# A change to a kernel

A Trainium2 kernel in raw Bass. Each change is traced through the code before it is run; then its result is given, and at the end why.

## The inputs

From the reference program:

~~~python
kernel_name = 'mk_seq_preln_d2_jaxref_r4_1acac3'
~~~

The reference program's inputs, by name, type and shape:

~~~text
L0_attn_x: float32 [4, 2048, 256]
L0_attn_ln1_w: float32 [256]
L0_attn_mu_r: float32 [256]
L0_attn_mu_k: float32 [256]
L0_attn_mu_v: float32 [256]
L0_attn_mu_w: float32 [256]
L0_attn_mu_g: float32 [256]
L0_attn_Wr: float32 [256, 256]
L0_attn_Wk: float32 [256, 256]
L0_attn_Wv: float32 [256, 256]
L0_attn_Wg: float32 [256, 256]
L0_attn_Wo: float32 [256, 256]
L0_attn_w0: float32 [256]
L0_attn_wA: float32 [256, 64]
L0_attn_wB: float32 [64, 256]
L0_attn_u: float32 [16, 16]
L0_attn_gn_w: float32 [16, 16]
L0_attn_gn_b: float32 [16, 16]
L0_attn_ln2_w: float32 [256]
L0_attn_ffn_w1: float32 [256, 1024]
L0_attn_ffn_w2: float32 [1024, 256]
L0_ffn_shared_up: float32 [2, 128, 256]
L0_ffn_shared_down: float32 [2, 256, 128]
L0_ffn_routed_up: float32 [16, 128, 256]
L0_ffn_routed_down: float32 [16, 256, 128]
L0_ffn_router_w: float32 [16, 256]
L1_attn_W_in: float32 [1024, 256]
L1_attn_W_conv: float32 [512, 1, 4]
L1_attn_b_conv: float32 [512]
L1_attn_W_x: float32 [32, 512]
L1_attn_W_dt: float32 [512, 512]
L1_attn_b_dt: float32 [512]
L1_attn_W_out: float32 [256, 512]
L1_attn_A_log: float32 [512, 16]
L1_attn_D: float32 [512]
L1_ffn_router_w0: float32 [256, 32]
L1_ffn_wg0: float32 [32, 256, 128]
L1_ffn_wu0: float32 [32, 256, 128]
L1_ffn_wd0: float32 [32, 128, 256]
L1_ffn_router_w1: float32 [256, 32]
L1_ffn_wg1: float32 [32, 256, 128]
L1_ffn_wu1: float32 [32, 256, 128]
L1_ffn_wd1: float32 [32, 128, 256]
~~~

## The kernel

This version passes the check below. Parts that the changes do not touch are left out, as marked.

~~~python
from contextlib import ExitStack
import concourse.bass as bass
from concourse import mybir
P = 128
ALU = mybir.AluOpType
ACT = mybir.ActivationFunctionType
F32 = mybir.dt.float32
EPS_LN = 1e-5
EPS_RMS = 1e-6
EPS_GN = 1e-5
LANE_STEP = 8192
A_COLS = ("mu_r", "mu_k", "mu_v", "mu_w", "mu_g", "ln1_w", "ln2_w", "w0", "u")
A_COLS_BY_VALUE = ("gn_w", "gn_b")
class Mark:
    def __init__(self, lane, ordinal, body):
        self.lane, self.ordinal, self.body = lane, ordinal, body
class Lane:
    def __init__(self, nc, engine, name, stack):
        self.engine = engine
        self.sem = stack.enter_context(nc.semaphore(name))
        self.pause = stack.enter_context(nc.semaphore(name + "_pause"))
        self.base, self.count, self.waited, self.body, self.last = 0, 0, {}, 0, None
    def begin(self, base, body):
        self.base, self.count, self.waited, self.body = base, 0, {}, body
    def mark(self, instruction):
        self.count += 1
        instruction.then_inc(self.sem, 1)
        self.last = Mark(self, self.count, self.body)
        return self.last
    def after(self, *marks):
        for m in marks:
            if m is None or m.body != self.body or self.waited.get(m.lane, 0) >= m.ordinal:
                continue
            self.waited[m.lane] = m.ordinal
            self.engine.wait_ge(m.lane.sem, m.lane.base + m.ordinal)
    def after_alone(self, *marks):
        self.after(*marks)
        self.engine.sem_inc(self.pause, 1)
    def finish(self):
        assert self.count < LANE_STEP
        if self.count:
            self.engine.wait_ge(self.sem, self.base + self.count)
        self.engine.sem_inc(self.sem, LANE_STEP - self.count)
class Lanes:
    def __init__(self, nc, phase, stack):
        self.pe = Lane(nc, nc.tensor, f"{phase}_pe", stack)
        self.act = Lane(nc, nc.scalar, f"{phase}_act", stack)
        self.dve = Lane(nc, nc.vector, f"{phase}_dve", stack)
        self.pool = Lane(nc, nc.gpsimd, f"{phase}_pool", stack)
        self.sp = Lane(nc, nc.sync, f"{phase}_sp", stack)
        self.all = [self.pe, self.act, self.dve, self.pool, self.sp]
        self.bodies = 0
    def begin(self, index):
        self.bodies += 1
        for lane in self.all:
            lane.begin(index * LANE_STEP + 1, self.bodies)
        for lane in self.all:
            for other in self.all:
                if other is not lane:
                    lane.engine.wait_ge(other.sem, other.base)
        self.sp.engine.sem_inc(self.sp.pause, 1)
    def prime(self):
        for lane in self.all:
            lane.engine.sem_inc(lane.sem, 1)
    def finish(self):
        for lane in self.all:
            lane.finish()
    def so_far(self):
        return [lane.last for lane in self.all if lane.last is not None]
class Banks:
    def __init__(self, tensor, first, count):
        self.tensor, self.first, self.count, self.turn = tensor, first, count, 0
        self.freed = [None] * count
    def begin(self):
        self.turn, self.freed = 0, [None] * self.count
    def take(self, lane):
        i = self.turn % self.count
        self.turn += 1
        assert self.freed[i] != "held"
        lane.after(self.freed[i])
        self.freed[i] = "held"
        return i, self.tensor[:, self.first + i, :]
    def claim(self, lane):
        while all(f == "held" for f in self.freed):
            yield
        while self.freed[self.turn % self.count] == "held":
            self.turn += 1
        return self.take(lane)
class Shared:
    def __init__(self, tensor):
        self.tensor, self.readers = tensor, []
    def claim(self, *lanes):
        for lane in lanes:
            lane.after(*self.readers)
        self.readers = []
class Background:
    def __init__(self, *streams):
        self.streams = [[rate, 0.0, list(stages)] for rate, stages in streams]
    def pull(self):
        for stream in self.streams:
            stream[1] += stream[0]
            while stream[1] >= 1 and stream[2]:
                stream[1] -= 1
                self.advance(stream[2])
            stream[1] = min(stream[1], 1.0)
    @staticmethod
    def advance(stages):
        try:
            next(stages[0])
        except StopIteration:
            stages.pop(0)
    def advance_all(self):
        for _, _, stages in self.streams:
            if stages:
                self.advance(stages)
    def drain(self, until=lambda: False):
        while any(stages for _, _, stages in self.streams) and not until():
            self.advance_all()
def abreast(*stages):
    stages = list(stages)
    while stages:
        for stage in list(stages):
            try:
                next(stage)
            except StopIteration:
                stages.remove(stage)
            yield
def load(nc, sem, pairs):
    for dst, src in pairs:
        nc.sync.dma_start(dst, src).then_inc(sem, 16)
    return 16 * len(pairs)
class Columns:
    sent = 0
def matmuls(nc, out, pairs):
    for n, (lhsT, rhs) in enumerate(pairs):
        Columns.sent += 2 * max(P, out.shape[1])
        last = nc.tensor.matmul(out, lhsT, rhs, start=(n == 0), stop=(n == len(pairs) - 1))
    return last
def layer0_phase(nc, psum, consts, I, L, sems, x_in, x_out, second_layer):
    C, D, H, DK, LORA, F = 512, 256, 16, 16, 64, 1024
    E, SH, TOP = 16, 2, 4
    KB, TL, HP, FB = D // P, C // P, P // DK, F // P
    NCH = x_in.shape[0] * x_in.shape[1] // C
    HALF = C // 2
    with ExitStack() as st, ExitStack() as scanning:
        sb = lambda name, shape, dt=F32: st.enter_context(nc.sbuf_tensor("a_" + name, shape, dt))
        brief = lambda name, shape, dt=F32: scanning.enter_context(nc.sbuf_tensor("a_" + name, shape, dt, side="right"))
        sem = lambda name: sems.enter_context(nc.semaphore("a_" + name))
# ... lines 149 to 151 left out
        W = {n: brief(n, [P, KB, D]) for n in ("Wr", "Wk", "Wv", "Wg")}
# ... lines 153 to 158 left out
        centre = sb("centre", [P, P])
        chunk_mask = sb("chunk_mask", [P, NCH + 1])
        names = A_COLS + A_COLS_BY_VALUE
        col_pack = sb("cols", [P, len(names), KB])
# ... lines 163 to 168 left out
        NV, NS, NP = 6, 4, 6
        kv, S, prod = brief("kv", [P, NV, C + 1]), brief("S", [P, NS, C + 1]), brief("prod", [P, NP, C])
        v_rows = nc.dram_tensor("v_rows", (2, D, C), F32).ap()
# ... lines 172 to 181 left out
        NHE, NHF, NG = 4, 2, 3
# ... lines 183 to 185 left out
        g_rows = nc.dram_tensor("g_rows", (2, E, C), F32).ap()
# ... lines 187 to 193 left out
        R = {n: sb("router_" + n, w) for n, w in (("peak", [P, TL]), ("total", [P, TL]), ("prob", [P, TL, E]), ("best", [P, TL, 8]), ("chosen", [P, TL, E]))}
# ... lines 195 to 221 left out
        OB, EB, FD, G = 0, Banks(psum, 2, 2), Banks(psum, 4, 1), Banks(psum, 5, 3)
        flat = lambda ap: ap.rearrange("p a b -> p (a b)")
        m_done, in_small, now, ends = {}, [], [0], []
        def is_done(*names):
            return all(n in m_done for n in names)
        def rest(steps):
            until = now[0] + steps
            for _ in range(3 * steps):
                if now[0] >= until:
                    break
                yield
# ... lines 233 to 238 left out
                m = dve.mark(nc.vector.bn_aggr(mv[i][:, t, :], stats[i][:, t, :]))
            if i:
                yield from rest(1)
                return log_root(rstd[i], mv[i][:, :, 1], eps_gn, m)
            dve.after(m)
            dve.mark(nc.vector.tensor_scalar(roots[:, 0:TL], mv[i][:, :, 1], EPS_LN, None, ALU.add))
            m = dve.mark(nc.vector.tensor_scalar(roots[:, TL:], mv[i][:, :, 1], 1.0 + EPS_RMS, EPS_RMS * EPS_LN, ALU.mult, ALU.add))
            yield from rest(2)
            pool.after(m)
            return pool.mark(nc.gpsimd.tensor_tensor(roots[:, :], roots[:, :], neghalf[:, :], ALU.pow))
        def log_root(v, square, eps, m):
            nc.scalar.preload_act_table_set("natural_log_exp_and_others")
            act.after(m)
            m = act.mark(nc.scalar.activation(v[:, :], square, ACT.Ln, bias=eps[:, 0:1]))
            act.after(m)
            return act.mark(nc.scalar.activation(v[:, :], v[:, :], ACT.Exp, scale=-0.5))
        def shifted(i, scale, m):
            dve.after(m)
            return dve.mark(nc.vector.scalar_tensor_tensor(out=shift[i][:, :], in0=mv[i][:, :, 0], scalar=-1.0, in1=scale, op0=ALU.mult, op1=ALU.mult))
        def scaled(dst, src, scale, bias):
            for t in range(TL):
                if t == TL // 2:
                    yield
                if bias is None:
                    m = act.mark(nc.scalar.activation(dst[:, t, :], src[:, t, :], ACT.Copy, scale=scale[:, t:t + 1]))
                else:
                    m = act.mark(nc.scalar.activation(dst[:, t, :], src[:, t, :], ACT.Identity, scale=scale[:, t:t + 1], bias=bias[:, t:t + 1]))
            return m
        def transposed(src, dst, m_src, scale=None):
            marks = []
            for kb in range(KB):
                i, bank = yield from G.claim(pe)
                pe.after(m_src)
                for t in range(TL):
                    m = nc.tensor.transpose(bank[:, t * P:(t + 1) * P], src[:, t, kb * P:(kb + 1) * P], ident[:, :])
                Columns.sent += TL * P
                m = pe.mark(m)
                yield
                act.after(m)
                if scale is None:
                    m = act.mark(nc.scalar.copy(dst(kb), bank))
                else:
                    m = act.mark(nc.scalar.activation(dst(kb), bank, ACT.Copy, scale=scale(kb)))
                G.freed[i] = m
                marks.append(m)
            return marks
        def load_xa(c):
            sp.after(m_done.get(("xa free", c - 1)), *(m_done["x1 free", c - 3] if c >= 3 else []))
            nc.sync.dma_start(xa[:, :, :], chunk_of(chunks_in, c)).then_inc(s_xa, 16)
        def load_xb(c):
            slot = c % 2
            if c >= 2:
                sp.engine.wait_ge(s_store[slot], 16 * (c // 2))
            nc.sync.dma_start(xb[slot][:, :, :], chunk_of(chunks_in, c)).then_inc(s_xb[slot], 16)
        def incoming(c):
            while c >= 2 and not is_done(("xa asked", c)):
                yield
            dve.engine.wait_ge(s_xa, c * 16 + 16)
            m = yield from normalise(xa, 0, ())
            yield
            yield from rest(1)
            dve.after(m)
            m = shifted(0, roots[:, TL:], m)
            m_done["shift", c] = dve.mark(nc.vector.scalar_tensor_tensor(out=ln_shift[c % 3][:, :], in0=mv[0][:, :, 0], scalar=-1.0, in1=roots[:, 0:TL],
                                                                         op0=ALU.mult, op1=ALU.mult))
            m_done["roots read", c] = dve.mark(nc.vector.tensor_copy(ln_rstd[c % 3][:, :], roots[:, 0:TL]))
            yield
            act.after(m)
            m_done["xa free", c] = yield from scaled(ha, xa, roots[:, TL:], shift[0])
        def before(c):
            slot = c % 2
            rT, kT, vT = rk[slot][:, 0], rk[slot][:, 1], rv[slot]
            while not is_done(("xa free", c)):
                yield
            m = m_done["xa free", c]
            dve.after(m_done.get(("mixed", c - 1)))
            m_halo = dve.mark(nc.vector.tensor_scalar(hT[:, :, 0], hT[:, :, C], chunk_mask[:, c:c + 1], None, ALU.mult))
            if c == 0:
                yield
            act.after(m_halo)
            marks = yield from transposed(ha, lambda kb: hT[:, kb, 1:C + 1], m, lambda kb: cols["ln1_w"][:, kb:kb + 1])
            yield
            m_xx = []
            for kb in range(KB):
                dve.after(*marks)
                m_xx.append(dve.mark(nc.vector.tensor_tensor(xx[:, kb, :], hT[:, kb, 0:C], hT[:, kb, 1:C + 1], ALU.subtract)))
            xm_free = [m_done.get(("xm free", c - 1, i)) for i in range(2)]
            def mixed(n, mu):
                buf = xm[n % 2]
                dve.after(xm_free[n % 2])
                for kb in range(KB):
                    dve.after(m_xx[kb])
                    m = dve.mark(nc.vector.scalar_tensor_tensor(out=buf[:, kb, :], in0=xx[:, kb, :], scalar=cols[mu][:, kb:kb + 1],
                                                                in1=hT[:, kb, 1:C + 1], op0=ALU.mult, op1=ALU.add))
                return buf, m
            def project(n, mu, w, dst, free):
                buf, m_x = mixed(n, mu)
                yield
                for ob in range(KB):
                    i, bank = yield from G.claim(pe)
                    pe.after(m_x)
                    m = xm_free[n % 2] = pe.mark(matmuls(nc, bank, [(w[:, kb, ob * P:(ob + 1) * P], buf[:, kb, :]) for kb in range(KB)]))
                    yield
                    act.after(m, *free)
                    m = G.freed[i] = act.mark(nc.scalar.copy(dst[:, ob, :], bank))
                return m
            while c >= 2 and not is_done(("scanned", c - 2)):
                yield
            scanned = m_done.get(("scanned", c - 2), [])
            buf, m = mixed(0, "mu_w")
            yield
            while in_small:
                yield
            in_small.append("lora")
            i, bank = yield from G.claim(pe)
            if c == 0:
                pe.engine.wait_ge(s_mid, loaded_mid)
                dve.engine.wait_ge(s_mid, loaded_mid)
                m_done["centre"] = dve.mark(nc.vector.tensor_tensor(centre[:, :], ident[:, :], same_head[:, :], ALU.subtract))
            pe.after(m)
            m = xm_free[0] = pe.mark(matmuls(nc, bank[0:LORA, :], [(wA[:, kb, :], buf[:, kb, :]) for kb in range(KB)]))
            yield
            act.after(m)
            if m_done.get("stored gates", 0):
                act.engine.wait_ge(s_gout, 16 * m_done["stored gates"])
            m_lora = G.freed[i] = act.mark(nc.scalar.activation(lora[:, :], bank[0:LORA, :], ACT.Tanh))
            yield
            products = []
            for ob in range(KB):
                i, bank = yield from G.claim(pe)
                pe.after(m_lora)
                m = m_done["lora free"] = pe.mark(matmuls(nc, bank, [(wB[:, ob * P:(ob + 1) * P], lora[:, :])]))
                products.append((i, bank, m))
            yield
            for ob, (i, bank, m) in enumerate(products):
# ... lines 374 to 390 left out
            xm_free[1] = m_ruk
            buf, m_x = mixed(4, "mu_v")
            yield
            for ob in range(KB):
# ... lines 395 to 406 left out
            yield from rest(2)
            buf, m_x = mixed(6, "mu_g")
            m_done["mixed", c] = m_x
            yield
            for ob in range(KB):
# ... lines 412 to 433 left out
            m_done["ready", c] = [m_k, m_r, m_decay]
        def head_norm(c, kb):
            slot = c % 2
            names = [("summed", c, kb), ("bonus", c, kb), ("gate", c, kb)]
            while not is_done(*names):
                yield
            ok, sqk = o[:, kb, :], sq[:, :]
            while not is_done(("normed", c, 0)) if kb else c >= 1 and not is_done(("o free", c - 1)):
                yield
            yield from rest(2)
            dve.after(m_done["summed", c, kb], m_done["bonus", c, kb], m_done.get(("o free", c - 1)))
            m = dve.mark(nc.vector.tensor_tensor(ok, rv[slot][:, kb, :], psum[:, OB + kb, :], ALU.add))
            yield
            pe.after(m)
            m_even = m = pe.mark(matmuls(nc, psum[:, OB + kb, :], [(centre[:, :], ok)]))
            yield
            act.after(m, m_done.get(("normed", c, 0)) if kb else m_done.get(("normed", c - 1, 1)))
            m = act.mark(nc.scalar.activation(sqk, psum[:, OB + kb, :], ACT.Square))
            yield
            i, bank = yield from G.claim(pe)
            pe.after(m)
            m = pe.mark(matmuls(nc, bank, [(same_head[:, :], sqk)]))
            yield
            nc.scalar.preload_act_table_set("natural_log_exp_and_others")
            act.after(m)
            m = G.freed[i] = act.mark(nc.scalar.activation(sqk, bank, ACT.Ln, bias=eps_gn[:, 0:1]))
            act.after(m)
            m = act.mark(nc.scalar.activation(sqk, sqk, ACT.Exp, scale=-0.5))
            yield from rest(1)
            dve.after(m, m_even)
            m = m_done["o free bank", c, kb] = dve.mark(nc.vector.scalar_tensor_tensor(out=ok, in0=psum[:, OB + kb, :], scalar=cols["gn_w"][:, kb:kb + 1],
                                                                                       in1=sqk, op0=ALU.mult, op1=ALU.mult))
            dve.after(m, m_done["gate", c, kb])
            m = dve.mark(nc.vector.scalar_tensor_tensor(out=ok, in0=ok, scalar=cols["gn_b"][:, kb:kb + 1], in1=gate[slot][:, kb, :], op0=ALU.add, op1=ALU.mult))
            m_done["normed", c, kb] = m
        def attention_out(c):
            slot = c % 2
            xb_ = xb[slot]
            yield from head_norm(c, 1)
            if c == 0:
                pe.engine.wait_ge(s_late, loaded_late)
# ... lines 475 to 479 left out
            for half in range(2):
# ... lines 481 to 488 left out
                yield
            while c + 2 < NCH and not is_done(("xa free", c + 2)):
                yield
            act.engine.wait_ge(s_xb[slot], 16 * (c // 2) + 16)
# ... lines 493 to 561 left out
        def feed_forward_out(c, half, j, sums, m_down):
            yield from rest(1)
            dve.after(m_down, m_done["summed x", c])
            part = flat(xb[c % 2][:, 2 * half:2 * half + 2, :])
            FD.freed[j] = m_done["mid", c, half] = dve.mark(nc.vector.tensor_tensor(part, part, sums, ALU.add))
# ... lines 567 to 640 left out
        def fetch_gate(c, e):
            if e == 0:
                sp.engine.wait_ge(s_gout, 16 * c + 16)
            n = c * E + e
            sp.after(m_done.get(("gate used", n - NG)))
            nc.sync.dma_start(g_rep[:, n % NG, :], g_rows[c % 2, e:e + 1, :].rearrange("a t -> (a t)").partition_broadcast(P)).then_inc(s_grep[n % NG], 16)
        def experts(c):
# ... lines 648 to 652 left out
            NE = SH + E
# ... lines 654 to 691 left out
        def experts_out(c, banks, m_down):
            slot = c % 2
            xb_ = xb[slot]
            yield from rest(2)
            dve.after(m_down, m_done["read x", c])
            for half, (i, bank) in enumerate(banks):
                part = flat(xb_[:, 2 * half:2 * half + 2, :])
                m = EB.freed[i] = dve.mark(nc.vector.tensor_tensor(part, part, bank, ALU.add))
            yield
            sp.after(m)
            nc.sync.dma_start(chunk_of(chunks_out, c), xb_[:, :, :]).then_inc(s_store[slot], 16)
            m_done["out", c] = True
        def block_work(expert_chunk, ff_chunk):
            work = experts(expert_chunk) if expert_chunk is not None else iter(())
            more, fed = True, ff_chunk is None
            while more or not fed:
                if not fed and is_done(("h2T", ff_chunk)):
                    yield from feed_forward(ff_chunk)
                    fed = True
                if more:
                    more = next(work, "end") != "end"
                yield
        steps = KB * DK
        CHAIN_RATE, BEFORE_RATE, NORM_RATE, LEAD = 3, 1.3, 1.5, 3
        PACE = 4800
        def scans(chunks):
# ... lines 718 to 721 left out
            background.streams[5][2] = ends
            main = background.streams[0][2]
            def fetch_channel(g, s, c):
                hb, v = divmod(s, DK)
                sp.after(m_scan.get(g - NV))
                at = hb * P + 32 * (v % 4) + 8 * (v // 4)
                rows = v_rows[c % 2, at:at + HP, :]
                nc.sync.dma_start(kv[:, g % NV, 1:C + 1], rows.unsqueeze(1).broadcast_to([HP, DK, C])).then_inc(s_vrep[g % NV], 16)
            for g in range(total + 7):
# ... lines 731 to 748 left out
                    hb, v = divmod(s, DK)
                    if s + LEAD < steps:
                        fetch_channel(g + LEAD, s + LEAD, c)
                    pool.engine.wait_ge(s_vrep[g % NV], 16 * (g // NV + 1))
                    m_kv[g] = pool.mark(nc.gpsimd.tensor_tensor(kv[:, g % NV, 1:C + 1], rk[slot][:, 1, hb, :], kv[:, g % NV, 1:C + 1], ALU.mult))
                q = g - 2
                if 0 <= q < total:
                    cq, sq_ = chunks[q // steps][0], q % steps
                    hb = sq_ // DK
                    if sq_ == 0:
                        dve.after(m_kept.get(q - 1))
                        m_start[0] = dve.mark(nc.vector.tensor_scalar(carry[:, :], carry[:, :], chunk_mask[:, cq:cq + 1], None, ALU.mult))
                    dve.after(m_kv[q], m_start[0], m_prod.get(q - NS), m_kept.get(q - NS + 3 - q % 4))
                    m_scan[q] = dve.mark(nc.vector.tensor_tensor_scan(S[:, q % NS, :], decay[cq % 2][:, hb, :], kv[:, q % NV, :], carry[:, sq_:sq_ + 1],
                                                                      ALU.mult, ALU.add))
                q = g - 3
                if 0 <= q < total:
                    cq, sq_ = chunks[q // steps][0], q % steps
                    dve.after(m_scan[q], m_sum.get((q - NP) // 4 * 4 + 3))
                    m_prod[q] = dve.mark(nc.vector.tensor_tensor(prod[:, q % NP, :], rk[cq % 2][:, 0, sq_ // DK, :], S[:, q % NS, 0:C], ALU.mult))
                    if sq_ == steps - 1:
                        m_done["scanned", cq] = [m_kv[q], m_prod[q]]
                q = g - 2
                if 0 <= q < total and q % 4 == 3:
                    dve.after(m_scan[q])
                    m_kept[q] = dve.mark(nc.vector.tensor_copy(carry[:, q % steps - 3:q % steps + 1], S[:, q % NS - 3:q % NS + 1, C]))
                q = g - 4
                if 0 <= q < total and q % 4 == 3:
                    cq, sq_ = chunks[q // steps][0], q % steps
                    hb, v = divmod(sq_, DK)
                    vl = v // 4
                    if vl == 0:
                        pe.after(m_done.get(("o free bank", cq - 1, hb)))
                    for k in range(4):
                        pe.after(m_prod[q - 3 + k])
                        m = nc.tensor.matmul(psum[32 * k:32 * k + 32, OB + hb, :], to_value[:, vl, :], prod[:, (q - 3 + k) % NP, :],
                                             start=(vl == 0), stop=(vl == 3), skip_group_check=True)
                    Columns.sent += 2 * C
                    m_sum[q] = pe.mark(m)
                    if vl == 3:
                        m_done["summed", cq, hb] = m_sum[q]
                if g < total:
                    if s >= steps // 2 and c + 2 < NCH and not is_done(("xa asked", c + 2)) and is_done(("xa free", c + 1)) and (c < 1 or is_done(("x1 free", c - 1))):
                        load_xa(c + 2)
                        m_done["xa asked", c + 2] = True
                    background.pull()
                    credit = min(credit + PACE, PACE + PACE // 2) - (Columns.sent - seen)
                    seen, target = Columns.sent, Columns.sent + credit
                    while main and Columns.sent < target:
                        sent = Columns.sent
                        for _ in range(3):
                            if main and Columns.sent == sent:
                                background.advance(main)
                        if Columns.sent == sent:
                            break
                    credit -= Columns.sent - seen
                    seen = Columns.sent
            return background
        def stages(c):
            def prepare():
                main, chain, inputs, ahead = [], [], [], [first, incoming(1)] if c == 0 else []
                if c >= 1:
                    main.append(block_work(c - 2 if c >= 2 else None, c - 1))
                    chain.append(attention_out(c - 1))
                    inputs.append(expert_inputs(c - 1))
                if c + 1 < NCH:
                    ahead.append(before(c + 1))
                if c + 2 < NCH:
                    ahead.append(incoming(c + 2))
                return main, chain, inputs, ahead, [head_norm(c, 0)]
            return prepare
        last = NCH - 1
        first = before(0)
        Background((1, [incoming(0), first])).drain(until=lambda: is_done(("ready", 0)))
        load_xa(1)
        left = scans([(c, stages(c)) for c in range(NCH)])
        left.streams[0][2].extend([block_work(last - 1, last), experts(last)])
        left.streams[1][2].append(attention_out(last))
        left.streams[2][2].append(expert_inputs(last))
        while not is_done(("normed", last, 1)):
            left.advance_all()
        scanning.close()
        def wait_stored(engine, chunks=None):
            for slot in range(2):
                engine.wait_ge(s_store[slot], 16 * (NCH // 2 if chunks is None else len(range(slot, chunks, 2))))
        left.streams[3][2].append(second_layer(wait_stored, [m_done["o free bank", last, kb] for kb in range(KB)]))
        left.drain()
    return EB.freed[0]
def layer1_phase(nc, psum, consts, I, L, sems, Z, route_of, x_in, x_out):
    C, D, E, N, KC = 512, 256, 512, 16, 4
    KB, EB, TL, NCH = D // P, E // P, C // P, x_in.shape[0] // C
    PER_SEQ = 4
    NE, GR, TOP, EX = Z.ne, Z.GROUPS, Z.TOP, Z.EXPERTS
    AX = mybir.AxisListType.X
    with ExitStack() as st, ExitStack() as early:
        sb = lambda name, shape, dt=F32: st.enter_context(nc.sbuf_tensor("c_" + name, shape, dt))
        soon = lambda name, shape, dt=F32: early.enter_context(nc.sbuf_tensor("c_" + name, shape, dt, side="right"))
        sem = lambda name: sems.enter_context(nc.semaphore("c_" + name))
        pe, act, dve, pool, sp = L.pe, L.act, L.dve, L.pool, L.sp
        s_load, s_rest, s_xa, s_xb, s_store, s_bout = (sem(n) for n in ("load", "rest", "xa", "xb", "store", "bout"))
        ident, neghalf, eps = consts["ident"], consts["neghalf"], consts["eps"]
        norm = [None, None]
        small = lambda place, i: {n: place(f"{n}{i}", [P, TL, *w]) for n, w in (("stats", [6]), ("mv", [2]), ("rstd", []), ("shift", []))}
        wait_stored, bank_marks = yield
        dead = L.so_far()
        W_in, W_dt = soon("W_in", [P, KB, 2 * E]), soon("W_dt", [P, EB, E])
        W_B = soon("W_B", [P, EB, N])
        col_pack = soon("cols", [P, EB, N + KC + 3])
        A = col_pack[:, :, 0:N]
        conv_w = col_pack[:, :, N:N + KC]
        b_conv, b_dt, skip = (col_pack[:, :, N + KC + i:N + KC + i + 1] for i in range(3))
        taps, skip_diag = soon("taps", [P, EB, KC, P]), soon("skip_diag", [P, EB, P])
        xs, dt, dtx = ([soon(f"{n}0", [P, EB, C])] for n in ("xs", "dt", "dtx"))
        gate = [soon("gate0", [P, TL, E])]
        xa, xT = soon("xa", [P, TL, D]), soon("xT", [P, KB, C])
        pre, tmp = soon("pre", [P, EB, C + KC - 1]), soon("tmp", [P, 2, C])
        B = tmp[0:N, 1, :]
        norm[0] = small(soon, 0)
        NB = 4
        b_rows = nc.dram_tensor("b_rows", (2, N, C), F32).ap()
        s_brep = [sem(f"brep{i}") for i in range(N // NB)]
        s_sorted = [sem(f"sorted{i}") for i in range(2)]
        NR, NX, DA, ND = 8, 6, 3, 3
        chunks = lambda ap: ap.rearrange("(c t p) d -> p c t d", p=P, t=TL)
        chunks_in, chunks_out = chunks(x_in), chunks(x_out)
        chunk_of = lambda view, c: view[:, c, :, :]
        flat = lambda ap: ap.rearrange("p a b -> p (a b)")
        G, YB = Banks(psum, 0, 3), 6
        G.freed = [*bank_marks, "held"]
        per_chunk = 16 * TL * Z.picks
        m_done = {}
        def is_done(*names):
            return all(n in m_done for n in names)
        LAG, POOL_LAG, GAP, SIZES_FROM = 2, 5, 6, 38
        def pause(n):
            for _ in range(n):
                yield
# ... lines 886 to 926 left out
        def load_xa(c):
            sp.after(m_done.get(("xa free", c - 1)))
            nc.sync.dma_start(xa[:, :, :], chunk_of(chunks_in, c)).then_inc(s_xa, 16)
        def load_xb(c):
            if c >= 1:
                sp.engine.wait_ge(s_store, c * 16)
                sp.after(m_done["xb free", c - 1])
            nc.sync.dma_start(xb[:, :, :], chunk_of(chunks_in, c)).then_inc(s_xb, 16)
        def opening():
# ... lines 936 to 953 left out
            yield from prepare(0)
            yield from main(0)
            yield from abreast(sizes(0, 4), prepare(1))
        def prepare(c):
            dve.engine.wait_ge(s_xa, c * 16 + 16)
            m = yield from normalise(xa, xa, norm[0], (), ())
            yield
            marks = yield from transposed(xa, xT, KB, m, [m_done.get(("xT free", c - 1))])
            m_done["xa free", c] = marks[-1]
            if c + 1 < NCH:
                load_xa(c + 1)
            m_done["xT", c] = marks
        def main(c):
            slot = c % 2
            xs_, gate_ = xs[slot], gate[slot]
# ... lines 969 to 972 left out
            if c % PER_SEQ == 0:
                dve.after(m_conv)
                m_halo = dve.mark(nc.vector.memset(pre[:, :, 0:KC - 1], 0.0))
            else:
                act.after(m_conv, m_done["pre", c - 1])
                m_halo = act.mark(nc.scalar.copy(pre[:, :, 0:KC - 1], pre[:, :, C:C + KC - 1]))
# ... lines 979 to 1083 left out
        def staggered(stages, gap):
            running, k = [], 0
            while stages or running:
                if stages and k % gap == 0:
                    running.append(stages.pop(0))
                k += 1
                for stage in list(running):
                    if next(stage, "end") == "end":
                        running.remove(stage)
                yield
        def after_scan(c):
# ... lines 1095 to 1142 left out
            if c < 2:
                dve.mark(nc.vector.tensor_scalar(xn_[:, :, D], token_row[:, :], float(c * C * TOP), None, ALU.add))
            ahead = route.ahead
            dve.after(m, m_done.get("ahead"))
            m = dve.mark(nc.vector.tensor_copy(ahead[:, 0, :], ahead[:, TL, :]))
            for t in range(TL):
                dve.after(m)
                m = dve.mark(nc.vector.tensor_tensor(ahead[:, t + 1, :], ahead[:, t, :], chosen[:, t, :], ALU.add))
            m_done["ahead"] = m
            yield from pause(LAG)
            i, bank = yield from G.claim(pe)
            pe.after(m)
            ranks = bank[:, 0:TL * NE]
            if c == NCH - 1:
                j, counts = yield from G.claim(pe)
                m_all = pe.mark(matmuls(nc, counts[:, 0:NE], [(ones[:, :], ahead[:, TL, :])]))
            pairs = [(tri[:, :], R["chosen"][:, :, :].rearrange("p r e -> p (r e)")), (ones[:, :], ahead[:, 0:TL, :].rearrange("p t e -> p (t e)"))]
            if c < NCH - 1:
                pairs.append((ones[0:1, :], route.room[0:1, :].unsqueeze(1).broadcast_to([1, TL, NE])))
            m_rank = m_done["yT free", c] = pe.mark(matmuls(nc, ranks, pairs))
            yield from pause(LAG)
            dve.after(m_rank)
            if c == NCH - 1:
                dve.after(m_all)
                m = G.freed[j] = dve.mark(nc.vector.tensor_scalar(over[:, :], counts[:, 0:NE], float(Z.room), None, ALU.is_gt))
# ... lines 1168 to 1221 left out
        AFTER_RATE, MAIN_RATE, SORT_RATE, AHEAD = 1.2, 0.8, 0.4, 2
        def fetch_rows(c, k, m):
            if k == 0:
                sp.engine.wait_ge(s_bout, c * 16 + 16)
            sp.after(m)
            nc.sync.dma_start(Brep[:, k * NB:(k + 1) * NB, :], b_rows[c % 2, k * NB:(k + 1) * NB, :].partition_broadcast(P)).then_inc(s_brep[k], 16)
        def scans():
            m_da, m_dbx, m_scan, m_sum, m_kept = ({} for _ in range(5))
            total = NCH * steps
            background = Background((AFTER_RATE, []), (MAIN_RATE, []), (SORT_RATE, []), (1.0, []), (1.0, []))
            after, ahead, sort, due, next_in = (stream[2] for stream in background.streams)
            def begin_sizes(c):
                if not is_done(("sizes", c)):
                    m_done["sizes", c] = True
                    due.append(sizes(c))
                    if c + 1 < NCH:
                        next_in.append(prepare(c + 1))
            m_done["sizes", 0] = True
            for k in range(N // NB):
                fetch_rows(0, k, None)
            for g in range(total + AHEAD + 6):
                c, s = divmod(g, steps)
                slot = c % 2
                if s == 0 and g < total:
# ... lines 1246 to 1248 left out
                    if c >= 1:
                        after.append(after_scan(c - 1))
                        sort.append(sort_rows(c - 1))
                    if c + 1 < NCH:
                        ahead.append(main(c + 1))
                if g < total:
                    e, n = divmod(s, N)
                    if n == 0:
                        background.drain(until=lambda: is_done(("dt", c, e)))
                    if n % 2 == 0:
# ... lines 1259 to 1262 left out
                        m_dbx[g] = m_dbx[g + 1] = pool.mark(nc.gpsimd.tensor_tensor(
                            dbx[:, r:r + 2, :], dtx[slot][:, e, :].unsqueeze(1).broadcast_to([P, 2, C]), Brep[:, n:n + 2, :], ALU.mult))
                    if e == EB - 1 and n % NB == NB - 1 and c + 1 < NCH:
                        if n == NB - 1:
                            background.drain(until=lambda: is_done(("stored", c + 1)))
# ... lines 1268 to 1271 left out
                if 0 <= q < total:
# ... lines 1273 to 1275 left out
                    if cq % PER_SEQ == 0:
                        first = 0.0
                    else:
                        first = carry[:, e, n:n + 1]
                        dve.after(m_kept.get(q - steps + 3 - n % 4))
# ... lines 1281 to 1313 left out
            marks = L.so_far()
            after.append(after_scan(NCH - 1))
            sort.append(sort_rows(NCH - 1))
            background.drain()
            return marks
# ... lines 1319 to 1332 left out
        R = router_buffers(nc, st, "c", GR, EX, TOP)
# ... lines 1334 to 1339 left out
        rest_loaded = load(nc, s_rest, [(W_out[:, :, :], I["c_W_out"]), (W_router[:, :, :], I["d_router"]), (iota[:, :], I["iota"]),
                                        (tri[:, :], I["tri"]), (token_row[:, :], I["token_row"]), (route.room[:, :], I["d_room"])])
        dve.mark(nc.vector.memset(route.ahead[:, TL, :], 0.0))
        dve.mark(nc.vector.memset(ones[:, :], 1.0))
        dve.mark(nc.vector.memset(two_chunks[:, :], float(2 * C * TOP - (TOP - 1))))
        scanned_out = scans()
        route.ended = s_store, 16 * NCH
        route.sorted = s_sorted, NCH // 2 * per_chunk
        route.scanned = scanned_out
def router(nc, L, G, xT, W_router, R, iota, weights, groups, experts, top, lag=1):
    TL, KB = 4, 2
    NE = groups * experts
# ... lines 1352 to 1397 left out
def router_buffers(nc, st, name, groups, experts, top):
    rows = 4 * groups
    shapes = {"peak": [P, rows], "total": [P, rows], "prob": [P, rows, experts], "best": [P, rows, 8], "index_f": [P, rows, top],
              "onehot": [P, rows, top, experts], "chosen": [P, rows, experts]}
    R = {n: st.enter_context(nc.sbuf_tensor(f"{name}_{n}", s, F32)) for n, s in shapes.items()}
    R["mv"] = st.enter_context(nc.sbuf_tensor(f"{name}_router_mv", [P, 4, 2], F32))
    R["rstd"] = st.enter_context(nc.sbuf_tensor(f"{name}_router_rstd", [P, 4], F32))
    R["index"] = st.enter_context(nc.sbuf_tensor(f"{name}_index", [P, rows, 8], mybir.dt.uint32))
    return R
class SortedExperts:
    GROUPS, EXPERTS, TOP, SLOTS = 2, 32, 2, 128
# ... lines 1409 to 1421 left out
class Route:
    def __init__(self, nc, st, tokens, sorted_rows):
        Z = self.sizes = SortedExperts(tokens)
        self.sorted_rows = sorted_rows
        sb = lambda name, shape, dt=F32: st.enter_context(nc.sbuf_tensor("route_" + name, shape, dt))
        self.weights = sb("weights", [P, tokens // P, Z.picks])
        self.room, self.to_annex = sb("room", [P, Z.ne]), sb("to_annex", [P, Z.ne])
        self.xn = [sb(f"xn{i}", [P, 4, Z.width]) for i in range(2)]
        self.to_row = sb("to_row", [P, 2, 4, Z.picks], mybir.dt.int32)
        self.ahead = sb("ahead", [P, 5, Z.ne])
        self.tri, self.ones = sb("tri", [P, P]), sb("ones", [P, P])
def sorted_experts_phase(nc, psum, consts, I, L, sems, route, x_in, results, out):
    Z = route.sizes
    C, D = 512, 256
    KB, TL, TT = D // P, C // P, x_in.shape[0] // P
    PK, NE, E, TOP, GR, SL = Z.picks, Z.ne, Z.EXPERTS, Z.TOP, Z.GROUPS, Z.SLOTS
    NCH, NT = TT // TL, Z.tiles
    I32 = mybir.dt.int32
    WE = (KB + 1) * 2 * P
    weights, ones, before, ident = route.weights, route.ones, route.ahead[:, TL, :], consts["ident"]
    NX, NY, N3, NID, AHEAD = 8, 6, 4, 16, 6
    BLOCK = 4
    with ExitStack() as st:
        sb = lambda name, shape, dt=F32: st.enter_context(nc.sbuf_tensor("d_" + name, shape, dt))
        sem = lambda name: sems.enter_context(nc.semaphore("d_" + name))
        pe, act, dve, pool, sp = L.pe, L.act, L.dve, L.pool, L.sp
        s_load, s_out = sem("load"), sem("out")
        s_w = [sem(f"w{i}") for i in range(E // BLOCK)]
        s_x, s_y, s_acc = ([sem(f"{n}{i}") for i in range(k)] for n, k in (("x", NX), ("y", NY), ("acc", NCH)))
        s_pad = [sem(f"pad{i}") for i in range(NE // BLOCK)]
        LATE = 8
        PLACES = 2 * E - LATE
        w = st.enter_context(nc.sbuf_tensor("d_w", [P, PLACES * WE], F32, side="right"))
        UNIT = 2 * TOP * D
        units = TT // 2
        SECOND, LATER = (PLACES - E) * WE, (PLACES - LATE) * WE
        acc = w[:, LATER - TT * D:LATER].rearrange("p (t d) -> p t d", d=D)
        BEFORE = LATER - TT * D
# ... lines 1460 to 1473 left out
        def passing(rows, width):
            scratch[0] += width
            return w[0:rows, scratch[0] - width:scratch[0]]
        plan, of_f, pad_f = passing(NE, NE + NT + GR), passing(1, 2 * GR * NT), passing(1, NE)
        unused, aside, turn, late = (passing(1, GR * NT) for _ in range(4))
        PITCH, ROOM, ANNEX, ANNEXES, ZEROS = (n // SL for n in (Z.pitch, Z.room, Z.annex, Z.annexes, Z.zeros))
        one_row = passing(1, NT)
        to_end, tile_no, in_group = plan[:, 0:NE], plan[:, NE:NE + NT], plan[:, NE + NT:]
        def fetch_weights(g, n):
            at = (PLACES - 2 - (g * E + 2 * n) % PLACES) * WE
            block = w[:, at:at + 2 * WE].rearrange("p (e k) -> p e k", e=2)
            nc.sync.dma_start(block, I["d_experts"][2 * n + g * E:2 * n + g * E + 2].rearrange("e p k -> p e k")).then_inc(s_w[2 * n // BLOCK], 16)
        sp.after(*route.scanned)
        EARLY = 6
# ... lines 1488 to 1579 left out
        TB, GU, HT, DN = (Banks(psum, i, 2) for i in (0, 2, 4, 6))
        m_T, m_xT, m_up, m_h, m_hT, m_hx, m_dn, m_y, m_to = ({} for _ in range(9))
        at_row, at_w, at_pad = {}, {}, {}
        def numbers(table, at, engine, last):
            return nc.values_load_multi_w_load_instructions(table[0:1, at:at + 4], engines=[engine], min_val=0, max_val=last,
                                                            skip_runtime_bounds_check_because="the plan is clamped on the chip")[1]
        padded = lambda block: 16 * (BLOCK + (block % (E // BLOCK) == 0))
        def pad(block):
            g = block * BLOCK // E
            if block * BLOCK % E == 0:
                nc.sync.dma_start(tiles_of[g][ZEROS], zeros[:, :]).then_inc(s_pad[block], 16)
            for row in numbers(of_pad, block * BLOCK, nc.sync.engine, Z.rows - SL):
                nc.sync.dma_start(route.sorted_rows[g][bass.ds(row, SL), :], zeros[:, :]).then_inc(s_pad[block], 16)
        def fetch_rows(j):
            if j % BLOCK == 0 and j % NT < E:
                block = (j // NT * E + j % NT) // BLOCK
                sp.engine.wait_ge(s_pad[block], padded(block))
            if j % 4 == 0:
                for k, v in enumerate(numbers(of_tile, (j // NT * 2 + 1) * NT + j % NT, nc.sync.engine, Z.rows // SL - 1)):
                    at_row[j + k] = v
            sp.after(m_T.get(j - NX), m_to.get(j - NX))
            nc.sync.dma_start(xs[:, j % NX, :], row_of(j, at_row.pop(j))).then_inc(s_x[j % NX], 16)
        def scatter(j):
            pool.after_alone(m_y[j], m_to[j])
            nc.gpsimd.indirect_dma_start(out=results[j // NT], in_=ys[:, j % NY, :], in_offset=None,
                                         out_offset=bass.IndirectOffsetOnAxis(ap=to_row[:, j % NID:j % NID + 1], axis=0),
                                         bounds_check=Z.results + NID * P - 1).then_inc(s_y[j % NY], 16)
        def fetch_sums(c):
            sp.after(m_dn[NT - 1])
            nc.sync.dma_start(acc[:, c * TL:(c + 1) * TL, :], chunk_of(x_in, c)).then_inc(s_acc[c], 16)
        m_used = {}
        def fetch_results(g, u):
            if u == 0:
                sp.after(m_dn[(g + 1) * NT - 1])
                for slot in range(NY):
                    sp.engine.wait_ge(s_y[slot], 16 * len(range(slot, (g + 1) * NT, NY)))
            n = (NG0, NG1)[g]
            sp.after(m_used.get((g, u - n, TOP - 1)))
            nc.sync.dma_start(got[u % n], results_of[g][:, u, :, :, :]).then_inc(s_got[u % n], 16)
        def got_before(i):
            return len(range(i, units, NG0)) if i < NG0 else 0
        def add_results(g, u, k):
            i = u % (NG0, NG1)[g]
            if k == 0:
                dve.engine.wait_ge(s_got[i], 16 * (u // (NG0, NG1)[g] + 1 + (got_before(i) if g else 0)))
                if g == 0 and u % 2 == 0:
                    dve.engine.wait_ge(s_acc[u // 2], 16)
            dve.after(m_used.get((g, u, k - 1)))
            for t in range(2):
                m = dve.mark(nc.vector.scalar_tensor_tensor(out=acc[:, 2 * u + t, :], in0=got[i][:, t, k, :], scalar=weights[:, 2 * u + t, g * TOP + k:g * TOP + k + 1],
                                                            in1=acc[:, 2 * u + t, :], op0=ALU.mult, op1=ALU.add))
            m_used[g, u, k] = m
        sp.after(m_plan, m_pad, m_zeros)
        pe.after(m_plan)
        PADS = 3
# ... lines 1635 to 1641 left out
        for s in range(total + 5):
# ... lines 1643 to 1709 left out
            if j >= 0:
                if j % 8 == 0 and j // 8 < NCH:
                    fetch_sums(j // 8)
                if j % 4 == 0 and j // 4 < units:
# ... lines 1714 to 1739 left out
        for i in range(NG1):
            nc.sync.wait_ge(s_got[i], 16 * (got_before(i) + len(range(i, units, NG1))))
        for i in range(NCH):
            nc.sync.wait_ge(s_acc[i], 16)
        nc.sync.wait_ge(s_out, 16 * NCH)
        nc.all_engine_barrier()
def build(nc, I, out):
    with ExitStack() as st:
        T, D = out.shape[0] * out.shape[1], out.shape[2]
        consts = {"ident": st.enter_context(nc.sbuf_tensor("ident", [P, P], F32)),
                  "eps": st.enter_context(nc.sbuf_tensor("eps", [P, 1], F32)),
                  "neghalf": st.enter_context(nc.sbuf_tensor("neghalf", [P, 8], F32))}
        psum = st.enter_context(nc.psum_tensor("psum", [P, 8, 512], F32))
        x2, x3 = (nc.dram_tensor(n, (T, D), F32).ap() for n in ("x2", "x3"))
        sorted_rows = [nc.dram_tensor(f"sorted_rows{g}", (SortedExperts(T).rows, SortedExperts(T).width), F32).ap() for g in range(SortedExperts.GROUPS)]
        results = [nc.dram_tensor(f"results{g}", (SortedExperts(T).results + 16 * P, D), F32).ap() for g in range(SortedExperts.GROUPS)]
        L, sems = Lanes(nc, "all", st), st
        routes = []
        def route_of():
            routes.append(Route(nc, st, T, sorted_rows))
            return routes[0]
# ... lines 1761 to 1766 left out
def next_or_end(stages, value):
    try:
        stages.send(value)
    except StopIteration:
        return True
    return False
def shape_constants():
# ... lines 1774 to 1776 left out
    mask = np.tile((np.arange(chunks + 1) % per_seq != 0)[None, :], (P, 1))
    tokens, per_group = 4 * 2048, 32
    Z = SortedExperts(tokens)
    e, tiles = np.arange(Z.ne), np.arange(Z.tiles)
    same_group = e[:, None] // per_group == e[None, :] // per_group
    room = np.tile(np.arange(per_group) * Z.pitch, Z.GROUPS)[None, :]
    plan = [same_group & (e[:, None] <= e[None, :]), np.tile(tiles, (Z.ne, 1)), e[:, None] // per_group == np.arange(Z.GROUPS)[None, :]]
# ... lines 1784 to 1787 left out
    return {"same_head": (p[:, None] % 8 == p[None, :] % 8).astype(np.float32) / dk, "to_value": to_value,
            "of_head": (h[:, None] == p[None, :] % 8).astype(np.float32),
            "tri": (p[:, None] < p[None, :]).astype(np.float32), "d_plan": np.concatenate([a.astype(np.float32) for a in plan], axis=1),
            "d_room": np.tile(room, (P, 1)).astype(np.float32), "d_aside_row": (p[:, None] + P * np.arange(16)[None, :]).astype(np.float32),
            "token_row": (Z.TOP * (p[:, None] + P * np.arange(4)[None, :])).astype(np.float32),
            "iota": np.tile(np.arange(32, dtype=np.float32), (P, 1)), "ident": np.eye(P, dtype=np.float32),
            "chunk_mask": mask.astype(np.float32)}
def value_order():
    import numpy as np
    p = np.arange(P)
    rows = (p % 8) * 16 + (p % 32) // 8 * 4 + p // 32
    return np.concatenate([rows, rows + P])
def by_rows(w):
    return w.reshape(-1, P, w.shape[-1]).transpose(1, 0, 2)
# ... lines 1802 to 1832 left out
def kernel(**inputs):
# ... lines 1834 to 1840 left out
    for name, a in list(layouts(inputs).items()) + list(shape_constants().items()):
        a = _np.ascontiguousarray(a)
        arrays[f"in_{name}"] = a
        aps[name] = nc.dram_tensor(f"in_{name}", a.shape, _mybir.dt.from_np(a.dtype), kind="ExternalInput").ap()
    out = nc.dram_tensor("out_x", inputs["L0_attn_x"].shape, _mybir.dt.float32, kind="ExternalOutput").ap()
# ... lines 1846 to 1849 left out
~~~

## The check

Each version is built for the chip and then run in the instruction-level simulator with its race detector on. The run must end, and the outputs must be finite and agree with the reference within bounds. A version can fail by a data race, a semaphore race, a deadlock, NaN or inf, wrong values, a read of memory that it has not written, or a refusal by the build. The simulator fills memory that was never written with NaN and refuses most reads of bytes that still belong to an earlier tile. The race detector takes semaphore waits and drains, with what follows from them, as order. Queue order serves between TensorE's matmuls and transposes, except in the row-tile case below; on another engine it does not order a compute instruction's write after an earlier compute instruction's read, whatever the distance. It also counts as data races, when nothing orders them, two engines on one PSUM bank and 32-partition quadrant, reads included; two matmuls from different row tiles of one tiling mode into one bank and quadrant; and two Pool instructions in which different Q7 cores both read or both write the same 16 partitions, the cores being counted from each operand's start partition. A wait on an engine's compute instruction covers its earlier compute instructions. Most reads of SBUF or PSUM bytes last written under another tensor's name are refused, padding included.

## Change 1, to the kernel above

~~~diff
--- before.py
+++ after.py
@@ -303,7 +303,9 @@
                                                                          op0=ALU.mult, op1=ALU.mult))
             m_done["roots read", c] = dve.mark(nc.vector.tensor_copy(ln_rstd[c % 3][:, :], roots[:, 0:TL]))
             yield
-            act.after(m)
+            while c >= 1 and not is_done(("mixed", c - 1)):
+                yield
+            act.after(m, m_done.get(("mixed", c - 1)))
             m_done["xa free", c] = yield from scaled(ha, xa, roots[:, TL:], shift[0])
         def before(c):
             slot = c % 2
@@ -813,9 +815,7 @@
                     inputs.append(expert_inputs(c - 1))
                 if c + 1 < NCH:
                     ahead.append(before(c + 1))
-                if c + 2 < NCH:
-                    ahead.append(incoming(c + 2))
-                return main, chain, inputs, ahead, [head_norm(c, 0)]
+                return main, chain, inputs, ahead, [head_norm(c, 0)] + ([incoming(c + 2)] if c + 2 < NCH else [])
             return prepare
         last = NCH - 1
         first = before(0)
~~~

### Trace

1. Hunks.
- Hunk 1, `incoming(c)`: before `scaled(ha, xa, roots[:, TL:], shift[0])`, a generator loop until `("mixed", c - 1)` exists and an ACT wait on that DVE mark. It touches `ha`, `xa`, `roots`, `shift[0]` and the lane semaphores.
- Hunk 2, `stages`: `incoming(c + 2)` leaves the `ahead` list, where it followed `before(c + 1)`, and follows `head_norm(c, 0)` in the last list. No buffer, bank or shape changes.

2. `ha`: can ACT overwrite it while PE still transposes the previous chunk? The list order used to forbid that; now the loop must. `m_done["mixed", c] = m_x` is set after `mixed(6, "mu_g")`, late in `before(c)`. For c = 2, chunk 1's mixed work reads `xx`, made by DVE behind `dve.after(*marks)`; those marks are ACT copies behind `act.after(m)` on PE's transposes. All of them have been generated and waited for before `scaled` of chunk 2. The WAR on `ha` against PE's transposes is ordered, on the ACT lane itself too.

3. The DVE half of `incoming(c)` lies before the new loop, so it may now run beside `before(c - 1)`. Which of its buffers are shared? It begins with `dve.engine.wait_ge(s_xa, c * 16 + 16)`. That load was issued behind `sp.after(m_done.get(("xa free", c - 1)), ...)`, the last ACT instruction reading `xa`, `roots` and `shift[0]` for chunk c - 1. Full DMA completion therefore orders DVE's rewrites after ACT's reads, independently of list position.

4. Within DVE, does the rewrite of `roots` follow the earlier copy `ln_rstd[...] <- roots[:, 0:TL]`? Issue order would not suffice. For chunk 2, `normalise` prints `m = dve.mark(nc.vector.bn_aggr(...))` followed by `dve.after(m)` before the `roots` writes. That self wait names a mark later than chunk 1's copy and covers it. Pool's pow waits on the later DVE mark. The first lines of `normalise`, with the statistics writes, are left out.

5. `ln_shift[c % 3]` and `ln_rstd[c % 3]`: slot 0 is used by chunks 0 and 3. `load_xa(3)` waits on `*(m_done["x1 free", c - 3])`, chunk 0's marks, and DVE waits for that load. An earlier list position does not bypass this.

6. Does `before(c)` read anything that an early `incoming(c + 1)` writes? Printed reads are `ha`, `hT`, `cols`, `xx`, `xm`, and not `roots` or `mv`. `ha` is guarded by step 2.

7. Generator deadlock, first trips. `incoming(0)` skips the loop because c = 0. `first = before(0)` is drained until `("ready", 0)` and then stands in `ahead` in front of `incoming(1)`, so `("mixed", 0)` exists before `incoming(1)` starts, and it passes. With `steps` = 2*16 = 32, chunk 0 asks for xa 2 once s >= 16 and xa 1 is free. `head_norm(0, 0)` has its sum at q = 15, g = 19; then `incoming(2)` needs `("mixed", 1)`, produced by `before(1)` in `ahead`, a separate stream.

8. Middle trip, chunk c. `attention_out(c - 1)` waits for `("xa free", c + 1)`. Its producer, `incoming(c + 1)`, was queued behind `head_norm(c - 1, 0)`. That needs `("o free", c - 2)` from `attention_out(c - 2)`, and xa c is an earlier entry of the same list. `before(c)` needs xa c and scan c - 2. Each dependency goes to an older chunk, so no cycle appears.

9. Could the request be missed? The loop asks for chunk c + 2 only during chunk c, needing xa c + 1 and `("x1 free", c - 1)`. The old `incoming(c + 1)` followed all of `before(c)`. The new one needs only `("mixed", c)` and `head_norm(c - 1, 0)`, whose sum exists at s = 19 of the previous chunk. That leaves much of chunk c for the remaining yields. The stream's rate and the splice of the lists, lines 718 to 748, are left out, so exact timing stays open.

10. Last trips: for c = NCH - 2 and NCH - 1 the conditional adds an empty list, and the old guard was the same. Semaphore waits from `act.after` name marks already emitted, so no hardware cycle arises; lane counts change by no mark.

11. Forecast: a pass is expected. The riskiest new access is ACT's write of `ha` beside `before(c - 1)`, closed by `act.after(m, m_done.get(("mixed", c - 1)))` with its generator loop. The remaining risk is a stall of the builder's streams through an unseen use of `ends`.

Verdict before the run: it passes the check (chance of passing: 73 in 100).

### Result

The version passed the check.

## Why change 1 passed

A near version failed with a data race:

~~~text
RaceCondition: Single-core race (core 0)
READ(a_ha) without proper synchronization with prior op WRITE(a_ha) which is Activation instruction #39, but this READ is only synchronized with Activation instructions through #37.
Prior Instruction I-684 : ACT Activation wait:S[all_dve]>=143 out=[dt.float32@a_ha_set:[[1024, 128], [1, 256]]] in=[dt.float32@a_xa_set:[[1024, 128], [1, 256]], dt.float32@a_shift0_set:[[4, 128], [1, 1]], dt.float32@a_roots_set+4:[[8, 128], [1, 1]], 0] func=ActivationFunctionType.Identity  update:S[all_act]++1
[cut]
~~~

From that version to this one:

~~~diff
--- before.py
+++ after.py
@@ -304,5 +304,7 @@
             m_done["roots read", c] = dve.mark(nc.vector.tensor_copy(ln_rstd[c % 3][:, :], roots[:, 0:TL]))
             yield
-            act.after(m)
+            while c >= 1 and not is_done(("mixed", c - 1)):
+                yield
+            act.after(m, m_done.get(("mixed", c - 1)))
             m_done["xa free", c] = yield from scaled(ha, xa, roots[:, TL:], shift[0])
         def before(c):
~~~

`transposed(ha, ...)` in `before(c - 1)` has PE read the single buffer `ha`, and `scaled(ha, xa, ...)` in `incoming(c)` has ACT overwrite it. Before the change, list order kept them apart: `ahead` held `before(c + 1)` and then `incoming(c + 2)`. Hunk 2 moves `incoming(c + 2)` into another list, so hunk 1 must supply the order.

It does so in two parts. The loop on `("mixed", c - 1)` delays emission until chunk c - 1's mixing work exists. `act.after(m, m_done.get(("mixed", c - 1)))` then makes ACT wait for it. That DVE mark follows the `xx` subtractions, which wait by `dve.after(*marks)` for ACT copies, each behind `act.after(m)` on PE's transposes. So PE's reads of `ha` end first.

The near version lacks exactly these lines and had only `act.after(m)`. Its message shows ACT I-684, waiting only for `S[all_dve]>=143`, writing `a_ha` as Activation instruction #39, while a read of `a_ha` was synchronized only through #37. The reader is not named. It is likely a read in `before(c - 1)`, with the next chunk's write emitted in front of it. The rule that an unordered read and write is a data race comes from the check and the message.

On a chip. No chip run of this version is shown, and a pass in the simulator leaves that open.

The trace in hindsight. The forecast was right. Step 2 traced the mark back to the transposes of `ha`.

Step 6 is false in "Printed reads are `ha`, `hT`, `cols`, `xx`, `xm`": `before` also prints reads of `chunk_mask`, `lora`, `wA`, `wB` and others. Its point about `roots` and `mv` holds for the printed lines. Step 9 is false in "needs only": `incoming(c + 1)` also waits for `("xa asked", c + 1)` and its load, and `head_norm(c - 1, 0)` also needs bonus, gate and, from c - 1 = 1 on, "o free".

The pass settles the stream stall left open in steps 9 and 11 for this build. Steps 4 and 9 met left-out lines; step 8 placed the "o free" producer in `attention_out` without a printed line. Step 8 is also false in "Each dependency goes to an older chunk": its own `attention_out(c - 1)` waits for `("xa free", c + 1)`, of a later chunk, and `before(c)` waits for xa of its own chunk. Step 9 is also false in calling "lines 718 to 748" left out: lines 722 to 730 are printed.

To carry over. When a generator that rewrites a single buffer moves to another background list, check that a loop delays its emission and a semaphore wait reaches the buffer's last reader, since list order no longer supplies either.
